# A change to a kernel

A Trainium2 kernel in raw Bass. Each change is traced through the code before it is run; then its result is given, and at the end why.

## The inputs

From the reference program:

~~~python
kernel_name = 'mk_decoder_preln_d2_seqx_r4_0f6842'
~~~

The reference program's inputs, by name, type and shape:

~~~text
x: float32 [32, 256, 256]
ctx_1024: float32 [32, 256, 256]
_lenS2: int32 [32]
L0_attn_wq: float32 [256, 256]
L0_attn_wk_a: float32 [64, 256]
L0_attn_wk_b: float32 [256, 64]
L0_attn_wv_a: float32 [64, 256]
L0_attn_wv_b: float32 [256, 64]
L0_attn_wo: float32 [256, 256]
L0_xattn_Wq: float32 [1024, 256]
L0_xattn_bq: float32 [1024]
L0_xattn_Wk: float32 [1024, 256]
L0_xattn_bk: float32 [1024]
L0_xattn_Wv: float32 [1024, 256]
L0_xattn_bv: float32 [1024]
L0_xattn_Wo: float32 [256, 1024]
L0_xattn_bo: float32 [256]
L0_ffn_w_router: float32 [256]
L0_ffn_W1: float32 [256, 1024]
L0_ffn_b1: float32 [1024]
L0_ffn_W2: float32 [1024, 256]
L0_ffn_b2: float32 [256]
L1_attn_Wq: float32 [256, 256]
L1_attn_bq: float32 [256]
L1_attn_Wk: float32 [256, 256]
L1_attn_bk: float32 [256]
L1_attn_Wv: float32 [256, 256]
L1_attn_bv: float32 [256]
L1_attn_Wo: float32 [256, 256]
L1_attn_bo: float32 [256]
L1_xattn_Wq: float32 [256, 256]
L1_xattn_Wk: float32 [256, 256]
L1_xattn_Wv: float32 [256, 256]
L1_xattn_Wo: float32 [256, 256]
L1_ffn_weight: float32 [256, 256]
L1_ffn_alpha: float32 [1]
L1_ffn_bias: float32 [256]
~~~

## The kernel

This version passes the check below. Parts that the changes do not touch are left out, as marked.

~~~python
import numpy as np
import concourse.bass as bass
from concourse import mybir
from contextlib import ExitStack
F32 = mybir.dt.float32
BF16 = mybir.dt.bfloat16
I32 = mybir.dt.int32
ALU = mybir.AluOpType
ACT = mybir.ActivationFunctionType
AX = mybir.AxisListType
P = 128
B, S, D = 32, 256, 256
H, HD = 16, 16
XD = 64
FF = 1024
NT = S // P
ND = D // P
HT = P // HD
PAIRS = H // 2
KEEP = int(S * (1.0 - 0.9))
CAP = S // 2
NJ, NU = 16, 16
QUADS = NJ // 2
EPS = 1e-5
BIG = 2.0 ** 100
# ... lines 26 to 29 left out
WEIGHTS = {
# ... lines 31 to 38 left out
    "wt": [P, ND, D], "alpha": [P, 1], "fbias": [P, D],
    "lower": [P, NT, S], "iota": [P, S], "groupq": [8, NJ * H * NU], "groupk": [8, NJ * H * NU],
    "keyid": [P, NT],
}
FIRST = list(WEIGHTS)[:12]
def runs(text):
# ... lines 45 to 61 stand in the diff
    with es:
        def sb(name, shape, dt=F32):
            return es.enter_context(nc.sbuf_tensor(name, shape, dt))
        def sem(name):
            return es.enter_context(nc.semaphore(name))
# ... lines 67 to 73 left out
        sbq2 = sb("sbq2", [P, 2, ND])
# ... lines 75 to 79 left out
        bankT, bankM, bankH = banks("bankT", 2), banks("bankM", 3), banks("bankH", 3)
# ... lines 81 to 83 left out
        xin = sb("xin", [P, NT, D])
        xa = sb("xa", [P, NT, D])
        x3b = sb("x3b", [P, NT, D])
        x4 = sb("x4", [P, NT, D])
        ctxA = sb("ctxA", [P, ND, S])
        ctxB = sb("ctxB", [P, ND, S])
        lnH, lnT, lnM = norm_buffers("lnH"), norm_buffers("lnT"), norm_buffers("lnM")
        def attention_buffers(p, ln):
            return dict(kT=sb(p + "kT", [P, ND, S]), q2=sb(p + "q2", [P, ND, 2, S]), va=sb(p + "va", [P, NT, H, 2 * HD]),
                        ot=sb(p + "ot", [P, 4, S]), on=ln["xn"], onT=ln["xT"], rd=sb(p + "rd", [P, 2, NT, HT]))
        bufM = attention_buffers("m_", lnM)
        bufM.update(nm=sb("m_nm", [P, NT, QUADS, 2]), res=sb("m_res", [P, NT, QUADS, 2]),
                    sp=sb("m_sp", [P, NT, 2, QUADS, 3], BF16), m3=sb("m_m3", [P, 2 * S], BF16),
                    pT=[sb(f"m_pT{k}", [P, 2, 2 * S]) for k in range(2)])
        latT = lnM["xn"][:, 0, :]
        bufT = attention_buffers("t_", lnT)
        bufT.update(nm=sb("t_nm", [P, H, NT]), pr=sb("t_pr", [P, 2, NT, S]), pt=sb("t_pt", [P, 2, NT, S]))
        sc = sb("sc", [P, 3, NT, S])
        wk = sb("wk", [P, 2, NT, S])
# ... lines 103 to 105 left out
        taken = sp_ = bufT["pr"]
# ... lines 107 to 132 left out
        lenb = sb("lenb", [P, 1], I32)
# ... lines 134 to 143 left out
        s_w = sem("first_weights_loaded")
        s_w2 = sem("other_weights_loaded")
        s_set = sem("setup_done")
# ... lines 147 to 152 stand in the diff
                self[name] = sem(name)
                return self[name]
        g = Signals()
        with nc.Block() as block:
            @block.sync
            def _(sp):
                for n in FIRST:
                    sp.dma_start(w[n][:], w_in[n]).then_inc(s_w, 16)
                sp.dma_start(xin[:], x_in[0]).then_inc(g["x_in"], 16)
                for n in WEIGHTS:
                    if n in w and n not in FIRST:
                        sp.dma_start(w[n][:], w_in[n]).then_inc(s_w2, 16)
                        others.append(n)
            @block.vector
            def _(dve):
# ... lines 168 to 176 left out
                for wt, ws, wide in ((w["wq0"], w["wq0s"], True), (w["wkb"], w["wkbs"], False)):
# ... lines 178 to 180 left out
                    nc.vector.tensor_tensor(wt[:], wt[:], cos, ALU.mult).then_inc(s_rope, 1)
                    nc.vector.tensor_tensor(ws[:], ws[:], sin, ALU.mult).then_inc(s_rope, 1)
                dve.wait_ge(s_rope, 4)
                nc.vector.tensor_tensor(w["wq0"][:], w["wq0"][:], w["wq0s"][:], ALU.add).then_inc(s_rope, 1)
                nc.vector.tensor_tensor(w["wkb"][:], w["wkb"][:], w["wkbs"][:], ALU.add).then_inc(s_rope, 1)
                nc.vector.tensor_copy(ident_b[:], w["ident"][:]).then_inc(s_set, 1)
                nc.vector.tensor_copy(sel_b[:], w["sel"][:]).then_inc(s_set, 1)
# ... lines 188 to 193 stand in the diff
            with nc.Block() as block:
                @block.sync
                def _(sp):
                    sp.wait_ge(s_w2, 16 * len(others))
                    sp.dma_start(xq_area[XD:XD + 8, :], w_in["groupq"]).then_inc(s_group, 16)
                    sp.dma_start(xk_area[XD:XD + 8, :], w_in["groupk"]).then_inc(s_group, 16)
                    sp.wait_ge(s_group, 32)
# ... lines 201 to 221 left out
        def ln_dve(dve, k, x, ln):
            for t in range(NT):
                nc.vector.bn_stats(ln["st"][:, t, :], x[:, t, :]).then_inc(g[f"ln{k}_stat"], 1)
            yield
            dve.wait_ge(g[f"ln{k}_stat"], 2)
            for t in range(NT):
                nc.vector.bn_aggr(ln["mv"][:, t, :], ln["st"][:, t, :]).then_inc(g[f"ln{k}_stat"], 1)
        def ln_pool(pool, k, ln):
            yield
            pool.wait_ge(g[f"ln{k}_stat"], 4)
            nc.gpsimd.tensor_scalar(ln["rs"][:], ln["mv"][:, :, 1], EPS, 1.0, ALU.add, ALU.mult).then_inc(g[f"ln{k}_stat"], 1)
            yield
            pool.wait_ge(g[f"ln{k}_stat"], 5)
            nc.gpsimd.tensor_tensor(ln["rs"][:], ln["rs"][:], half_neg[:], ALU.pow).then_inc(g[f"ln{k}_rstd"], 1)
        def ln_dve2(dve, k, x, ln):
            dve.wait_ge(g[f"ln{k}_rstd"], 1)
            for t in range(NT):
                nc.vector.tensor_scalar(ln["xn"][:, t, :], x[:, t, :], ln["mv"][:, t, 0:1], ln["rs"][:, t:t + 1],
                                        ALU.subtract, ALU.mult).then_inc(g[f"ln{k}_xn"], 1)
        def ln_pe(pe, k, ln, bank):
            yield
            pe.wait_ge(g[f"ln{k}_xn"], 2)
            for d in range(ND):
                for t in range(NT):
# ... lines 246 to 256 stand in the diff
                for d in range(ND):
                    last = nc.tensor.matmul(bank[:, e * S:(e + 1) * S], wt[:, d, e * P:(e + 1) * P], xT[:, d, :],
                                            start=(d == 0), stop=(d == ND - 1))
            last.then_inc(done, 1)
        def project_N(bank, xT, wt, done):
            for t in range(NT):
                for d in range(ND):
                    last = nc.tensor.matmul(bank[:, t * D:(t + 1) * D], xT[:, d, t * P:(t + 1) * P], wt[:, d, :],
                                            start=(d == 0), stop=(d == ND - 1))
            last.then_inc(done, 1)
        def strip(pr):
            return pr // 4, 32 * (pr % 4)
        def at_scores(n, b, bank, i, masked=False):
            m, t = i // 2, i % 2
            for x in range(2):
                if masked:
                    nc.tensor.matmul(bank[x][:], mask_lhs[:], mrow[:].rearrange("p t s -> p (t s)"), start=True, stop=False,
                                     skip_group_check=True)
            for j in range(2):
                for x in range(2):
                    e, r = strip(2 * m + x)
                    last = nc.tensor.matmul(bank[x][:, j * S:(j + 1) * S], b["q2"][r:r + 32, e, j, t * P:(t + 1) * P],
                                            b["kT"][r:r + 32, e, :], start=not masked, stop=True, skip_group_check=masked)
                    if j == 1:
                        last.then_inc(g[n + "_s"], 1)
# ... lines 282 to 319 left out
                nc.tensor.matmul(bank[x][:], sel_b[:, 2 * m + x, :], b["m3"][:], start=True, stop=False, skip_group_check=True)
            for x in range(2):
                e, r = strip(2 * m + x)
                nc.tensor.matmul(bank[x][:], b["kT"][r:r + 32, e, c * P:(c + 1) * P],
                                 b["q2"][r:r + 32, e].rearrange("p j s -> p (j s)"), start=False, stop=True,
                                 skip_group_check=True).then_inc(g[n + "_st"], 1)
        def exps_T(act, n, b, bank, i, bias=None):
            c = i % 2
            for x in range(2):
# ... lines 329 to 334 left out
                nc.scalar.activation(b["pT"][c][:, x, :], bank[x][:], ACT.Exp,
                                     bias=0.0 if bias is None else bias[:, c:c + 1]).then_inc(g[n + "_ex"], 1)
        def at_values_T(pe, n, b, bank, i):
# ... lines 338 to 340 left out
            if i == 4:
                pe.wait_ge(g[n + "_ot"], 1)
            for x in range(2):
                for j in range(2):
                    r = 32 * (2 * x + j)
                    last = nc.tensor.matmul(bank[r:r + 32, S * (m % 2):S * (m % 2 + 1)], b["va"][:, c, 4 * m + 2 * x + j, :],
                                            b["pT"][c][:, x, S * j:S * (j + 1)], start=(c == 0), stop=(c == 1))
            last.then_inc(g[n + "_pv"], 1)
        def at_copy_ot(act, n, b, bank, half):
# ... lines 350 to 359 stand in the diff
                                               b["pr"][:, u % 2, j, c * P:(c + 1) * P], w["ident"][:])
            last.then_inc(g[n + "_tr"], 1)
        def at_copy_pt(act, n, b, bank, u):
            yield
            act.wait_ge(g[n + "_tr"], u + 1)
            if u >= 2:
# ... lines 366 to 372 stand in the diff
                for x in range(2):
                    for j in range(2):
                        r = 32 * (2 * x + j)
                        last = nc.tensor.matmul(bank[r:r + 32, 0:P], b["va"][:, c, 4 * m + 2 * x + j, :],
                                                b["pt"][:, x, c, j * P:(j + 1) * P], start=(c == 0), stop=(c == NT - 1))
            last.then_inc(g[n + "_pv"], 1)
# ... lines 379 to 385 stand in the diff
            for half in range(2):
                for q in range(4):
                    to = 2 * (q % 2) + q // 2
                    last = nc.tensor.transpose(banks[half][:, to * P:(to + 1) * P],
                                               b["ot"][:, 2 * half + q // 2, (q % 2) * P:(q % 2 + 1) * P], w["ident"][:])
            last.then_inc(g[n + "_ott"], 1)
        def at_out_dve(dve, n, b, banks):
            yield
            dve.wait_ge(g[n + "_ott"], 1)
            view = lambda k: banks[k][:].rearrange("p (t h c) -> p t h c", t=NT, c=2 * HD)
            for half in range(2):
                nc.vector.reciprocal(b["rd"][:, half], view(half)[:, :, :, HD]).then_inc(g[n + "_rd"], 1)
            for half in range(2):
                yield
                dve.wait_ge(g[n + "_rd"], half + 1)
                nc.vector.tensor_tensor(b["on"][:, :, half * P:(half + 1) * P].rearrange("p t (h c) -> p t h c", c=HD),
                                        view(half)[:, :, :, 0:HD],
                                        b["rd"][:, half].unsqueeze(3).broadcast_to([P, NT, HT, HD]), ALU.mult).then_inc(g[n + "_on"], 1)
        def at_out_pe2(pe, n, b, bank):
            yield
            pe.wait_ge(g[n + "_on"], 2)
            for e in range(ND):
                for t in range(NT):
                    last = nc.tensor.transpose(bank[:, e * S + t * P:e * S + (t + 1) * P], b["on"][:, t, e * P:(e + 1) * P], w["ident"][:])
            last.then_inc(g[n + "_ont"], 1)
        def at_out_act(act, n, b, bank):
            yield
            act.wait_ge(g[n + "_ont"], 1)
            nc.scalar.activation(b["onT"][:].rearrange("p e s -> p (e s)"), bank[:], ACT.Copy).then_inc(g[n + "_onT"], 1)
        def copy_q2(act, b, bank, ready, done, bias=None):
            yield
            act.wait_ge(ready, 1)
            for j in range(2):
                if bias is None:
                    nc.scalar.activation(b["q2"][:, :, j, :], bank[:].rearrange("p (e s) -> p e s", e=ND), ACT.Identity,
                                         scale=w["hmask"][:, j:j + 1]).then_inc(done, 1)
                else:
                    for e in range(ND):
                        nc.scalar.activation(b["q2"][:, e, j, :], bank[:, e * S:(e + 1) * S], ACT.Identity,
                                             scale=w["hmask"][:, j:j + 1], bias=bias[:, j, e:e + 1]).then_inc(done, 1)
                        yield
        def copy_all(act, dst, bank, ready, done):
            yield
            act.wait_ge(ready, 1)
            nc.scalar.activation(dst[:].rearrange("p e s -> p (e s)"), bank[:], ACT.Copy).then_inc(done, 1)
        def copy_values(act, n, b, bank):
            yield
            act.wait_ge(g[n + "_v"], 1)
            nc.scalar.activation(b["va"][:, :, :, 0:HD], bank[:].rearrange("p (t h c) -> p t h c", t=NT, c=HD),
                                 ACT.Copy).then_inc(g[n + "_va"], 1)
# ... lines 436 to 445 stand in the diff
                    pe.wait_ge(g["hm_ev"], 4 * (k - 1))
                wt, src = (("xwv", ctxA), ("xwq", lnH["xT"]), ("xwk", ctxA))[which]
# ... lines 448 to 452 left out
                last.then_inc(g["hm_proj"], 1)
# ... lines 454 to 464 left out
            for s in range(QUADS + 3):
# ... lines 466 to 486 left out
                if s >= 3:
# ... lines 488 to 490 left out
                    for uh in range(2):
                        for jo in range(2):
                            i = jo * 2 + uh
# ... lines 494 to 501 stand in the diff
                                            xot[:, jp, 8 * t:8 * t + 8].rearrange("p h a b -> p (h a b)"),
                                            w["xwo"][:, jp, :], start=(jp == 0), stop=(jp == QUADS - 1))
# ... lines 504 to 536 left out
            nc.tensor.matmul(bankH[0][:, 0:D], ones[0:1, :], w["b2"][:], start=False, stop=True).then_inc(g["md_y"], 1)
            yield
            pe.wait_ge(g["md_yff"], 1)
# ... lines 540 to 546 stand in the diff
                bias = (w["xb"][:, 2], bq8, w["xb"][:, 1])[which]
                for hp in range(2):
                    yield
                    act.wait_ge(g["hm_proj"], k + 1)
                    if k == 8:
                        act.wait_ge(g["hm_vtr"], 4)
                    for o in range(2):
                        h = 4 * quad + 2 * hp + o
                        nc.scalar.activation(dst[0:XD, :, 8 * h:8 * h + 8].rearrange("p (j a) u -> p j a u", a=2),
                                             bankH[k % 2][o * XD:(o + 1) * XD, hp * S:(hp + 1) * S].rearrange("p (a u j) -> p j a u", a=2, j=NJ),
                                             ACT.Identity, bias=bias[:, h:h + 1],
                                             scale=(XD ** -0.5 if which == 1 else 1.0)).then_inc(g["hm_ev"], 1)
# ... lines 559 to 565 left out
            for s in range(QUADS + 3):
                if s >= 3:
# ... lines 568 to 570 left out
                    nc.scalar.activation(xpt[q % 2].rearrange("p g c -> p (g c)"), bankH[2][:], ACT.Copy).then_inc(g["hm_pt"], 1)
                if s < QUADS:
                    for i in range(4):
# ... lines 574 to 576 left out
                        nc.scalar.activation(xp[s % 3][:, i, :], bankH[s % 2][:, i * P:(i + 1) * P], ACT.Exp,
                                             bias=xnm[:, c:c + 1], accum_out=xrs[:, c:c + 1]).then_inc(g["hm_ex"], 1)
                if s >= 3:
                    q = s - 3
                    yield
                    act.wait_ge(g["hm_o"], q + 1)
# ... lines 583 to 588 stand in the diff
            nc.scalar.activation(srow[:], bankH[2][:, 0:S], ACT.Copy).then_inc(g["md_srow"], 1)
            yield
            act.wait_ge(g["md_e"], 2)
            nc.scalar.activation(gate[:], scol[:], ACT.Exp, scale=-1.0).then_inc(g["md_gate"], 1)
            yield
            act.wait_ge(g["md_sel"], 1)
            nc.scalar.activation(selT[:].rearrange("p d c -> p (d c)"), bankH[0][:, 0:D], ACT.Copy).then_inc(g["md_selT"], 1)
            yield
            act.wait_ge(g["md_ptr"], 1)
            nc.scalar.activation(pickT[:].rearrange("p d c -> p (d c)"), bankH[1][:, 0:D], ACT.Copy).then_inc(g["md_pickT"], 1)
            yield
            act.wait_ge(g["md_h"], 2)
            for k in range(2):
                for f in range(4):
                    nc.scalar.activation(hid[:, 4 * k + f, :], bankH[2 - k][:, f * P:(f + 1) * P], ACT.Gelu_apprx_tanh,
                                         bias=w["b1"][:, 4 * k + f:4 * k + f + 1]).then_inc(g["md_hid"], 1)
# ... lines 605 to 613 stand in the diff
            for s in range(QUADS + 1):
                if s < QUADS:
# ... lines 616 to 619 left out
                if s >= 1:
                    q = s - 1
# ... lines 622 to 629 stand in the diff
            yield from ln_dve(dve, 2, xa, lnH)
            yield
            ln_dve2(dve, 2, xa, lnH)
# ... lines 633 to 646 left out
            for t in range(NT):
                yield
                dve.wait_ge(g["md_e"], 3 + t)
                nc.vector.tensor_scalar(pick[:, t, :], w["iota"][:, 0:CAP], rank[:, t:t + 1], None, ALU.is_equal).then_inc(g["md_e"], 1)
            yield
            dve.wait_ge(g["md_gate"], 1)
            nc.vector.tensor_scalar(gate1[:], gate[:], 1.0, None, ALU.add).then_inc(g["md_e"], 1)
# ... lines 654 to 658 left out
            dve.wait_ge(g["md_xh"], 1)
            dve.wait_ge(g["md_e"], 8)
# ... lines 661 to 670 stand in the diff
            for q in range(QUADS):
                yield
                pool.wait_ge(g["hm_rr"], q + 1)
                if q == 2:
# ... lines 675 to 738 stand in the diff
                for t in range(NT):
                    nc.scalar.activation(b["pr"][:, u % 2, t, :], sp_[:, u % 2, t, :], ACT.Exp,
                                         bias=b["nm"][:, u, t:t + 1]).then_inc(g["spa_ex"], 1)
# ... lines 742 to 767 stand in the diff
                n0 = link.n
                for r in range(ROUNDS):
                    if r:
                        yield
                    for t in range(NT):
                        if r:
                            link.wait(n0 + 2 * NT * r - NT + 1 + t)
                        top = m8[:, k, r, t, :] if r < ROUNDS - 1 else m8_last[:, k, t, 7:15]
                        link.inc(nc.vector.max(top, src[:, t, :]))
                    for t in range(NT):
                        link.wait(n0 + 2 * NT * r + 1 + t)
                        take = m8[:, k, r, t, :] if r < ROUNDS - 1 else m8_last[:, k, t, 0:8]
                        m = nc.vector.match_replace(out=wk[:, k, t, :], in_to_replace=take, in_values=src[:, t, :], imm_value=-BIG)
                        if r == ROUNDS - 1 and t == NT - 1:
                            m.then_inc(g["sp_top"], 1)
# ... lines 783 to 809 stand in the diff
                yield
# ... lines 811 to 827 left out
        def scalar_at(act, n, bias=None):
# ... lines 829 to 836 left out
        def vector_at(dve, n):
            for u in range(2 * PAIRS):
                yield from scores_max(dve, n, bufM, bankM, u)
            yield from at_out_dve(dve, n, bufM, bankM)
        def tensor_c(pe):
# ... lines 842 to 847 stand in the diff
            yield
# ... lines 849 to 859 left out
        def scalar_c(act):
            yield from copy_all(act, bufM["kT"], bankM[0], g["crs_k"], g["crs_kT"])
            yield from copy_values(act, "crs", bufM, bankM[1])
            yield from ln_act(act, 4, lnM, bankM[2])
            yield from copy_q2(act, bufM, bankM[0], g["crs_q"], g["crs_qT"])
            yield from scalar_at(act, "crs", keymask)
            yield from ln_act(act, 5, lnM, bankM[1])
# ... lines 867 to 872 stand in the diff
            link(nc.vector.tensor_copy(lenf[:], lenb[:]))
            nc.vector.tensor_scalar(mrow[0:1], w["iota"][0:1, :].unsqueeze(1).broadcast_to([1, NT, S]), lenf[0:1, 0:1], NEG,
                                    ALU.is_ge, ALU.mult).then_inc(g["mask_row"], 1)
            nc.vector.tensor_scalar(keymask[:], w["keyid"][:], lenf[:, 0:1], NEG, ALU.is_ge, ALU.mult).then_inc(g["mask_row"], 1)
# ... lines 877 to 889 left out
        def pool_c(pool):
            yield from ln_pool(pool, 4, lnM)
            yield from shift_split(pool, "crs", bufM)
            yield from ln_pool(pool, 5, lnM)
            yield
            pool.wait_ge(g["ln5_xn"], 2)
            nc.gpsimd.tensor_tensor(x4[:], x4[:], w["fbias"][:].unsqueeze(1).broadcast_to([P, NT, D]), ALU.add).then_inc(g["lin_xb"], 1)
        def tensor_m(pe):
# ... lines 898 to 901 left out
            for d in range(ND):
                last = nc.tensor.matmul(bankM[1][:, 0:S], w["wlat"][:, d, :], lnM["xT"][:, d, :], start=(d == 0), stop=(d == ND - 1))
            last.then_inc(g["lat_ps"], 1)
# ... lines 905 to 912 stand in the diff
            for t in range(NT):
                last = nc.tensor.matmul(bankM[1][:, t * D:(t + 1) * D], latT[:, t * P:(t + 1) * P], w["wvb"][:], start=True, stop=True)
# ... lines 915 to 917 left out
            pe.wait_ge(g["mla_onT"], 1)
# ... lines 919 to 925 stand in the diff
            yield from copy_q2(act, b, bankM[0], g["mla_q"], g["mla_qT"])
            yield from copy_all(act, b["kT"], bankM[2], g["mla_k"], g["mla_kT"])
            yield from copy_values(act, "mla", b, bankM[1])
# ... lines 929 to 937 stand in the diff
            yield from vector_at(dve, "mla")
            yield
            add_rows(dve, xin, bankM[0], xin, g["mla_y"], g["mla_x"])
        def pool_m(pool):
            yield from ln_pool(pool, 0, lnM)
            yield from shift_split(pool, "mla", bufM)
        mode = {}
        def chain(eng, name):
            def link(ins):
                link.inc(ins)
                link.wait(link.n)
            def inc(ins):
                link.n += 1
                ins.then_inc(g[name], 1)
                return ins
            def wait(v):
                eng.wait_ge(g[name], v)
            link.n = 0
            link.inc = inc
# ... lines 957 to 1016 stand in the diff
    i = {k: np.asarray(v) for k, v in inp.items()}
    rows = lambda a, n=P: c(a.reshape(a.shape[0] // n, n, a.shape[1]).transpose(1, 0, 2))
    swap = np.arange(D) ^ 1
# ... lines 1020 to 1029 left out
    u8 = np.tile(np.arange(8), 2 * NJ * H)
# ... lines 1031 to 1056 left out
def declare(nc, nb):
    ext = lambda n, s, dt, k="ExternalInput": nc.dram_tensor(n, tuple(s), dt, kind=k).ap()
    w_in = {n: ext("w_" + n, s, F32) for n, s in WEIGHTS.items()}
    x_in = ext("x_in", (nb, P, NT, D), F32)
    ctx_in = ext("ctx_in", (nb, P, ND, S), F32)
    lens_in = ext("lens_in", (nb, P, 1), I32)
# ... lines 1063 to 1069 left out
    arrays.update(x_in=x, ctx_in=ctx, lens_in=lens)
# ... lines 1071 to 1075 left out
~~~

## The check

Each version is built for the chip and then run in the instruction-level simulator with its race detector on. The run must end, and the outputs must be finite and agree with the reference within bounds. A version can fail by a data race, a semaphore race, a deadlock, NaN or inf, wrong values, a read of memory that it has not written, or a refusal by the build. The simulator fills memory that was never written with NaN and refuses most reads of bytes that still belong to an earlier tile.

## Change 1, to the kernel above

~~~diff
--- before.py
+++ after.py
@@ -45,17 +45,18 @@
     return "".join(t[0] * int(t[1:] or 1) for t in text.split())
 ORDER = {
     "pe": runs("""
-        t h c m h2 c t h2 t h t h t h2 c h2 t h2 c h2 t h c h2 t c t h c t h c h c t c h2 c t h c t2 h2 c h c3 t c2 h2 c2 h c2 t c h2 t c3 t
-        h c2 h2 c t h c3 h t h t h t h3 c t h m c t m2 t h m t h m2 t m2 h m t h m h m t h6 m t h2 m h t m4 t m2 t m3 t m5 t m t m t m t m t"""),
+        m g u c u g m u m2 u m2 g u m g u m u m g m u g m g m u g2 m g2 u m g u g2 m g u m2 g h m u m2 u m2 u m h2 u m3 u m u m2 u m u t m2
+        t c t2 c t h2 t h c h3 t h4 t c h3 t c h2 t c h2 c2 h c t c h2 c h t c t c h2 c2 h t c2 h2 c2 h t c2 h2 c h t c3 h2 c2 t c t h c t c
+        h c t h t h2 c h c h"""),
     "act": runs("""
-        t h c m h4 c2 t h3 t7 h4 t h t h3 c h2 t h t h2 t h c h t3 h3 t h3 t h t h t2 h3 t h4 t3 h4 t h t h4 t h t2 h c3 h2 t c2 h3 t c2 t2
-        h2 c2 h2 t c2 h2 t c3 h t h4 c2 t2 h c2 t h c t h2 t h t h c h t h t h t h t h t h t h c t4 m t m4 t h t2 h t h t4 h2 t h t m t2 h t
-        m2 t3 m2 t m2 t m2 t2 m2 t m3 t2 m2 t m2 t m t m t"""),
+        m g u c u2 m u m u m3 u3 g u g u g u2 g2 u3 g u m u m2 u2 m2 g h u3 m2 u m2 u2 m2 u m3 u h2 u h2 m2 u m3 u t m t c2 t7 c h2 t2 h3 c
+        h6 t2 h5 t h t2 h4 t h12 t h4 t2 h t3 h2 c h3 t c2 h2 c2 h4 c2 h t h c2 h4 c2 h t2 c3 h5 c2 t3 c2 t h c h t2 h2 t h2 c h t2 h t h2 c
+        h2"""),
     "dve": runs("""
-        t h c m t h t h c t h c3 t12 c2 t2 c2 t h c2 t h c2 t h c2 h t c2 t c2 h2 t c2 t2 h2 t3 h t4 h2 t4 h2 t2 h2 t c3 t h t2 c t c t c t
-        c t m t m t m t2 h t c h t h2 m2 t m2 h2 m2 h2 m2 h3 m2 t m2 t2 m2 t m2 t3 h2 t2 h t6 m3 t3 m t"""),
+        m g u c m2 u m u4 g u g u g u m2 g u m2 u2 m2 u g2 m2 g5 m2 u3 m2 u g u m2 u m2 u6 g u8 g h u3 m3 u t4 m c h c2 h c h t10 c2 t3 c2
+        t3 c2 h2 c2 t c2 h3 c4 t c2 h2 t5 h2 t2 h4 t4 h2 t4 c3 h c5"""),
     "pool": runs("""
-        t h c m t h t h t h c2 t10 h t2 h c t3 h t h t h t3 h t3 h t h t2 c2 t3 c t m2 t2 h3 t6 m t10"""),
+        m g u c m2 u4 g2 u4 g h u8 m u16 t4 c2 h3 t16 h2 c h t4 h t4 h2 t4 h t4 h c3"""),
 }
 def program(nc, x_in, ctx_in, lens_in, w_in, out):
     es = ExitStack()
@@ -147,6 +148,7 @@
         s_sum = sem("weight_sum_ready")
         s_rope = sem("rotated")
         s_group = sem("group_rows_loaded")
+        s_stored = sem("output_stored")
         others = []
         class Signals(dict):
             def __missing__(self, name):
@@ -188,6 +190,7 @@
                 dve.wait_ge(s_set, 2)
                 nc.vector.memset(mask_lhs[0:1, :], 1.0).then_inc(s_set, 1)
                 dve.wait_ge(s_rope, 6)
+                dve.wait_ge(g["x_in"], 16)
                 dve.wait_ge(s_set, 11)
         def setup_rest():
             n0 = 11
@@ -246,11 +249,9 @@
                     last = nc.tensor.transpose(bank[:, d * S + t * P:d * S + (t + 1) * P],
                                                ln["xn"][:, t, d * P:(d + 1) * P], w["ident"][:])
             last.then_inc(g[f"ln{k}_tr"], 1)
-        def ln_act(act, k, ln, bank, free=None):
+        def ln_act(act, k, ln, bank):
             yield
             act.wait_ge(g[f"ln{k}_tr"], 1)
-            if free is not None:
-                act.wait_ge(free, 1)
             nc.scalar.activation(ln["xT"][:].rearrange("p d s -> p (d s)"), bank[:], ACT.Copy).then_inc(g[f"ln{k}_xT"], 1)
         def project_T(bank, wt, xT, done):
             for e in range(ND):
@@ -350,10 +351,10 @@
             yield
             act.wait_ge(g[n + "_pv"], 4 * (half + 1))
             nc.scalar.activation(b["ot"][:, 2 * half:2 * half + 2].rearrange("p c s -> p (c s)"), bank[:], ACT.Copy).then_inc(g[n + "_ot"], 1)
-        def at_transpose(pe, n, b, bank, u):
+        def at_transpose(pe, n, b, bank, u, end):
             yield
             pe.wait_ge(g[n + "_ex"], 2 * (u + 1))
-            pe.wait_ge(g["sp_sc"], min(H, 2 * (u // 2 + 1) + u % 2 + 1))
+            pe.wait_ge(g["sp_sc"], min(end, 2 * (u // 2 + 1) + u % 2 + 1))
             for c in range(NT):
                 for j in range(2):
                     last = nc.tensor.transpose(bank[:, (2 * c + j) * P:(2 * c + j + 1) * P],
@@ -366,7 +367,7 @@
                 act.wait_ge(g[n + "_pv"], u // 2)
             nc.scalar.activation(b["pt"][:, u % 2].rearrange("p c s -> p (c s)"), bank[:], ACT.Copy).then_inc(g[n + "_pt"], 1)
         def at_values(pe, n, b, bank, i):
-            m, t = i // 2, i % 2
+            m = (i + PAIRS // 2) % PAIRS // 2
             yield
             pe.wait_ge(g[n + "_pt"], 2 * i + 2)
             for c in range(NT):
@@ -379,7 +380,8 @@
         def at_copy_step(act, n, b, bank, i):
             yield
             act.wait_ge(g[n + "_pv"], i + 1)
-            nc.scalar.activation(b["ot"][:].rearrange("p c s -> p (c s)")[:, i * P:(i + 1) * P], bank[:, 0:P], ACT.Copy).then_inc(g[n + "_ot"], 1)
+            k = (i + PAIRS // 2) % PAIRS
+            nc.scalar.activation(b["ot"][:].rearrange("p c s -> p (c s)")[:, k * P:(k + 1) * P], bank[:, 0:P], ACT.Copy).then_inc(g[n + "_ot"], 1)
         def at_out_pe1(pe, n, b, banks, copies):
             yield
             pe.wait_ge(g[n + "_ot"], copies)
@@ -436,10 +438,14 @@
         def add_rows(dve, out, bank, rows, ready, done):
             dve.wait_ge(ready, 1)
             nc.vector.tensor_tensor(out[:].rearrange("p t d -> p (t d)"), bank[:], rows[:].rearrange("p t d -> p (t d)"), ALU.add).then_inc(done, 1)
-        def tensor_h(pe):
+        def tensor_h1(pe):
             for k in range(12):
                 which, quad = k // 4, k % 4
                 yield
+                if k == 0:
+                    pe.wait_ge(g["ctxA_in"], 16)
+                    if mode["h2"]:
+                        pe.wait_ge(g["md_x3"], 2)
                 if k == 4:
                     pe.wait_ge(g["ln1_xT"], 1)
                 if k >= 2:
@@ -494,8 +500,8 @@
                             last = nc.tensor.matmul(bankH[2][jo * XD:(jo + 1) * XD, uh * P:(uh + 1) * P],
                                                     xv[:, 4 * q + i, :], xpt[q % 2][:, i, :], start=True, stop=True)
                     last.then_inc(g["hm_o"], 1)
-            yield
-            pe.wait_ge(g["hm_ot"], QUADS)
+        def tensor_h2(pe):
+            yield
             for t in range(NT):
                 for jp in range(QUADS):
                     last = nc.tensor.matmul(bankH[0][:, t * D:(t + 1) * D],
@@ -540,7 +546,7 @@
             for t in range(NT):
                 last = nc.tensor.matmul(bankH[2][:, t * D:(t + 1) * D], pickT[:, t, :], yff[:], start=True, stop=True)
             last.then_inc(g["md_u"], 1)
-        def scalar_h(act):
+        def scalar_h1(act):
             for k in range(12):
                 which, quad = k // 4, k % 4
                 dst = (xvT, xqT, xkT)[which]
@@ -583,6 +589,7 @@
                     for uh in range(2):
                         a = nc.scalar.activation(xot[:, q, :, uh, :], bankH[2][:, uh * P:(uh + 1) * P].rearrange("p (h u) -> p h u", u=8), ACT.Copy)
                     a.then_inc(g["hm_ot"], 1)
+        def scalar_h2(act):
             yield from ln_act(act, 2, lnH, bankH[1])
             yield
             act.wait_ge(g["md_sps"], 1)
@@ -605,9 +612,10 @@
             yield
             act.wait_ge(g["md_y"], 1)
             nc.scalar.activation(yff[:], bankH[0][:, 0:D], ACT.Copy).then_inc(g["md_yff"], 1)
-        def vector_h(dve):
-            link = chain(dve, "dveH")
-            yield
+        def vector_h1(dve):
+            yield
+            if mode["m"]:
+                dve.wait_ge(g["mla_x"], 1)
             yield from ln_dve(dve, 1, xin, lnH)
             yield
             ln_dve2(dve, 1, xin, lnH)
@@ -622,8 +630,9 @@
                     yield
                     dve.wait_ge(g["hm_ex"], 4 * q + 4)
                     nc.vector.reciprocal(xrr[:, 4 * q:4 * q + 4], xrs[:, 4 * q:4 * q + 4]).then_inc(g["hm_rr"], 1)
-            yield
-            dve.wait_ge(g["hm_xb"], 1)
+        def vector_h2(dve):
+            link = chain(dve, "dveH")
+            yield
             add_rows(dve, xa, bankH[0], xa, g["hm_y"], g["hm_x2"])
             yield
             dve.wait_ge(g["hm_x2"], 1)
@@ -661,10 +670,10 @@
             for t in range(NT):
                 nc.vector.scalar_tensor_tensor(xa[:, t, :], bankH[2][:, t * D:(t + 1) * D], gate2[:, t:t + 1], xa[:, t, :],
                                                ALU.mult, ALU.add).then_inc(g["md_x3"], 1)
-        def pool_h(pool):
+        def pool_h1(pool):
             yield from ln_pool(pool, 1, lnH)
             yield
-            if mode["t"]:
+            if mode["t1"]:
                 pool.wait_ge(g["ln3_xn"], 2)
                 pool.wait_ge(g["sp_xb"], 1)
             nc.gpsimd.tensor_tensor(xa[:], xin[:], w["xbo"][:].unsqueeze(1).broadcast_to([P, NT, D]), ALU.add).then_inc(g["hm_xb"], 1)
@@ -675,64 +684,63 @@
                     pool.wait_ge(g["hm_proj"], 8)
                 nc.gpsimd.tensor_tensor(xp[q % 3], xp[q % 3],
                                         xrr[:, 4 * q:4 * q + 4].unsqueeze(2).broadcast_to([P, 4, P]), ALU.mult).then_inc(g["hm_pn"], 1)
+        def pool_h2(pool):
             yield from ln_pool(pool, 2, lnH)
             yield
             pool.wait_ge(g["ln2_xn"], 2)
             nc.gpsimd.tensor_tensor(xa[:], xa[:], lnH["xn"][:], ALU.add).then_inc(g["md_xh"], 1)
-        def tensor_t(pe):
+        HALF = PAIRS // 2
+        def tensor_heads(pe, first):
             b = bufT
+            for i in range(first, first + HALF):
+                if i == first:
+                    yield
+                    if first:
+                        pe.wait_ge(g["spa_kT"], 2)
+                        pe.wait_ge(g["spa_va"], 1)
+                    at_scores("spa", b, bankT, (i + HALF) % PAIRS)
+                if i + 1 < first + HALF:
+                    yield
+                    if i == first:
+                        pe.wait_ge(g["sp_sc"], 2 * i + 2)
+                    else:
+                        pe.wait_ge(g["spa_ot"], i)
+                    at_scores("spa", b, bankT, (i + 1 + HALF) % PAIRS)
+                for x in range(2):
+                    yield from at_transpose(pe, "spa", b, bankT[x], 2 * i + x, 2 * first + H // 2)
+                yield from at_values(pe, "spa", b, bankT[0], i)
+        def tensor_t2(pe):
+            b = bufT
+            yield from tensor_heads(pe, 0)
+            yield from at_out_pe1(pe, "spa", b, bankT, HALF)
+            yield from at_out_pe2(pe, "spa", b, bankT[0])
+            yield
+            pe.wait_ge(g["spa_onT"], 1)
+            project_N(bankT[1], b["onT"], w["swo"], g["spa_y"])
+        def tensor_t1(pe):
             yield from ln_pe(pe, 3, lnT, bankT[0])
             yield
             pe.wait_ge(g["ln3_xT"], 1)
             project_T(bankT[0], w["swq"], lnT["xT"], g["spa_q"])
+            yield
+            if mode["t2"]:
+                pe.wait_ge(g["spa_x"], 1)
             project_T(bankT[1], w["swk"], lnT["xT"], g["spa_k"])
             yield
             pe.wait_ge(g["spa_qT"], 4)
             project_N(bankT[0], lnT["xT"], w["swv"], g["spa_v"])
-            yield
-            pe.wait_ge(g["spa_kT"], 2)
-            pe.wait_ge(g["spa_va"], 1)
-            at_scores("spa", b, bankT, 0)
-            for i in range(PAIRS):
-                if i + 1 < PAIRS:
-                    yield
-                    if i == 0:
-                        pe.wait_ge(g["sp_sc"], 2)
-                    else:
-                        pe.wait_ge(g["spa_ot"], i)
-                    at_scores("spa", b, bankT, i + 1)
-                for x in range(2):
-                    yield from at_transpose(pe, "spa", b, bankT[x], 2 * i + x)
-                yield from at_values(pe, "spa", b, bankT[0], i)
-            yield from at_out_pe1(pe, "spa", b, bankT, PAIRS)
-            yield from at_out_pe2(pe, "spa", b, bankT[0])
-            yield
-            pe.wait_ge(g["spa_onT"], 1)
-            project_N(bankT[1], b["onT"], w["swo"], g["spa_y"])
-        def scalar_t(act):
+            yield from tensor_heads(pe, HALF)
+        def raw(act, u, first):
+            yield
+            act.wait_ge(g["spa_s"], u + 1)
+            if u >= first + 3:
+                act.wait_ge(g["sp_mul"], u - 2)
+            nc.scalar.activation(sc[:, u % 3].rearrange("p t s -> p (t s)"), bankT[u % 2][:], ACT.Copy).then_inc(g["sp_sc"], 1)
+        def scalar_heads(act, first):
             b = bufT
-            yield from ln_act(act, 3, lnT, bankT[0])
-            yield from copy_q2(act, b, bankT[0], g["spa_q"], g["spa_qT"], bias=sbq2)
-            for e in range(ND):
-                yield
-                act.wait_ge(g["spa_k"], 1)
-                nc.scalar.activation(b["kT"][:, e, :], bankT[1][:, e * S:(e + 1) * S], ACT.Identity,
-                                     bias=w["sbk"][:, e:e + 1]).then_inc(g["spa_kT"], 1)
-            def raw(u):
-                yield
-                act.wait_ge(g["spa_s"], u + 1)
-                if u >= 3:
-                    act.wait_ge(g["sp_mul"], u - 2)
-                nc.scalar.activation(sc[:, u % 3].rearrange("p t s -> p (t s)"), bankT[u % 2][:], ACT.Copy).then_inc(g["sp_sc"], 1)
-            for u in range(3):
-                yield from raw(u)
-            for u in range(H):
-                yield
-                act.wait_ge(g["sp_top"], u + 1)
-                if u >= 2:
-                    act.wait_ge(g["spa_tr"], u - 1)
-                nc.scalar.activation(taken[:, u % 2].rearrange("p t s -> p (t s)"), wk[:, u % 2].rearrange("p t s -> p (t s)"),
-                                     ACT.Relu, bias=-1.0, scale=-2.0 / BIG).then_inc(g["sp_tk"], 1)
+            for u in range(first, first + 3):
+                yield from raw(act, u, first)
+            for u in range(first, first + H // 2):
                 yield
                 act.wait_ge(g["sp_mul"], u + 1)
                 act.wait_ge(g["spa_nm"], u + 1)
@@ -742,26 +750,27 @@
                 yield from at_copy_pt(act, "spa", b, bankT[u % 2], u)
                 if u % 2 == 1:
                     yield from at_copy_step(act, "spa", b, bankT[0], u // 2)
-                if u + 3 < H:
-                    yield from raw(u + 3)
-            yield from at_out_act(act, "spa", b, bankT[0])
-        def vector_t(dve):
+                if u + 3 < first + H // 2:
+                    yield from raw(act, u + 3, first)
+        def scalar_t2(act):
+            yield from scalar_heads(act, 0)
+            yield from at_out_act(act, "spa", bufT, bankT[0])
+        def scalar_t1(act):
             b = bufT
-            link = chain(dve, "dveT")
-            yield
-            yield from ln_dve(dve, 3, xa, lnT)
-            yield
-            ln_dve2(dve, 3, xa, lnT)
-            yield
-            dve.wait_ge(g["spa_v"], 1)
-            nc.vector.tensor_tensor(b["va"][:, :, :, 0:HD], bankT[0][:].rearrange("p (t h c) -> p t h c", t=NT, c=HD),
-                                    w["sbv"][:].rearrange("p (h c) -> p h c", c=HD).unsqueeze(1).broadcast_to([P, NT, H, HD]),
-                                    ALU.add).then_inc(g["spa_va"], 1)
-            for u in range(H):
+            yield from ln_act(act, 3, lnT, bankT[0])
+            yield from copy_q2(act, b, bankT[0], g["spa_q"], g["spa_qT"], bias=sbq2)
+            for e in range(ND):
+                yield
+                act.wait_ge(g["spa_k"], 1)
+                nc.scalar.activation(b["kT"][:, e, :], bankT[1][:, e * S:(e + 1) * S], ACT.Identity,
+                                     bias=w["sbk"][:, e:e + 1]).then_inc(g["spa_kT"], 1)
+            yield from scalar_heads(act, H // 2)
+        def vector_heads(dve, first, link):
+            for u in range(first, first + H // 2):
                 k = u % 2
                 yield
                 dve.wait_ge(g["sp_sc"], u + 1)
-                if u >= 2:
+                if u >= first + 2:
                     dve.wait_ge(g["sp_tk"], u - 1)
                     dve.wait_ge(g["sp_nm"], u - 1)
                 src = sc[:, u % 3]
@@ -783,27 +792,53 @@
                         else:
                             link.inc(m)
                     src = wk[:, k]
-            yield from at_out_dve(dve, "spa", b, bankT)
-            yield
-            dve.wait_ge(g["sp_xb"], 1)
-            if mode["c"]:
-                dve.wait_ge(g["stored"], 16)
+        def vector_t2(dve, link):
+            yield from vector_heads(dve, 0, link)
+            yield from at_out_dve(dve, "spa", bufT, bankT)
+            yield
+            dve.wait_ge(g["len_in"], 16)
             add_rows(dve, x4, bankT[1], x3b, g["spa_y"], g["spa_x"])
-        def pool_t(pool):
+        def vector_t1(dve, link):
             b = bufT
-            yield from ln_pool(pool, 3, lnT)
-            yield
-            nc.gpsimd.tensor_tensor(x3b[:], xa[:], w["sbo"][:].unsqueeze(1).broadcast_to([P, NT, D]), ALU.add).then_inc(g["sp_xb"], 1)
-            for u in range(H):
+            yield
+            dve.wait_ge(g["md_x3"], 2)
+            yield from ln_dve(dve, 3, xa, lnT)
+            yield
+            if mode["t2"]:
+                dve.wait_ge(g["spa_ont"], 1)
+            ln_dve2(dve, 3, xa, lnT)
+            yield
+            dve.wait_ge(g["spa_v"], 1)
+            nc.vector.tensor_tensor(b["va"][:, :, :, 0:HD], bankT[0][:].rearrange("p (t h c) -> p t h c", t=NT, c=HD),
+                                    w["sbv"][:].rearrange("p (h c) -> p h c", c=HD).unsqueeze(1).broadcast_to([P, NT, H, HD]),
+                                    ALU.add).then_inc(g["spa_va"], 1)
+            yield from vector_heads(dve, H // 2, link)
+        def pool_heads(pool, first):
+            b = bufT
+            for u in range(first, first + H // 2):
                 yield
                 pool.wait_ge(g["sp_top"], u + 1)
                 nc.gpsimd.tensor_scalar(mx0[:, u, :], m8[:, u % 2, 0, :, 0], 0.0, -1.0, ALU.max, ALU.mult).then_inc(g["sp_nm"], 1)
                 yield
+                if u >= first + 2:
+                    pool.wait_ge(g["spa_tr"], u - 1)
+                nc.gpsimd.tensor_scalar(taken[:, u % 2], wk[:, u % 2], -BIG, 1.0, ALU.is_equal, ALU.mult).then_inc(g["sp_tk"], 1)
+                yield
                 pool.wait_ge(g["sp_nm"], u + 1)
                 nc.gpsimd.tensor_copy(b["nm"][:, u, :], mx0[:, u, :]).then_inc(g["spa_nm"], 1)
                 yield
                 pool.wait_ge(g["sp_tk"], u + 1)
                 nc.gpsimd.tensor_tensor(sp_[:, u % 2], taken[:, u % 2], sc[:, u % 3], ALU.mult).then_inc(g["sp_mul"], 1)
+        def pool_t2(pool):
+            yield from pool_heads(pool, 0)
+        def pool_t1(pool):
+            yield from ln_pool(pool, 3, lnT)
+            yield
+            pool.wait_ge(g["md_x3"], 2)
+            if mode["t2"]:
+                pool.wait_ge(g["spa_x"], 1)
+            nc.gpsimd.tensor_tensor(x3b[:], xa[:], w["sbo"][:].unsqueeze(1).broadcast_to([P, NT, D]), ALU.add).then_inc(g["sp_xb"], 1)
+            yield from pool_heads(pool, H // 2)
         def tensor_at(pe, n, masked):
             b = bufM
             for i in range(8):
@@ -842,6 +877,8 @@
             b = bufM
             yield
             pe.wait_ge(g["ctxB_in"], 16)
+            if mode["m"]:
+                pe.wait_ge(g["mla_x"], 1)
             project_T(bankM[0], w["cwk"], ctxB, g["crs_k"])
             project_N(bankM[1], ctxB, w["cwv"], g["crs_v"])
             yield from ln_pe(pe, 4, lnM, bankM[2])
@@ -867,6 +904,9 @@
         def vector_c(dve):
             link = chain(dve, "dveC")
             yield
+            dve.wait_ge(g["spa_x"], 1)
+            if mode["m"]:
+                dve.wait_ge(g["mla_x"], 1)
             yield from ln_dve(dve, 4, x4, lnM)
             yield
             dve.wait_ge(g["len_in"], 16)
@@ -905,8 +945,6 @@
             project_T(bankM[0], w["wq0"], lnM["xT"], g["mla_q"])
             yield
             pe.wait_ge(g["latT"], 1)
-            if mode["c"]:
-                pe.wait_ge(g["lin_o"], 1)
             for e in range(ND):
                 last = nc.tensor.matmul(bankM[2][:, e * S:(e + 1) * S], w["wkb"][:, e * P:(e + 1) * P], latT, start=True, stop=True)
             last.then_inc(g["mla_k"], 1)
@@ -919,7 +957,7 @@
             project_N(bankM[0], b["onT"], w["wo0"], g["mla_y"])
         def scalar_m(act):
             b = bufM
-            yield from ln_act(act, 0, lnM, bankM[0], free=g["lin_y"] if mode["c"] else None)
+            yield from ln_act(act, 0, lnM, bankM[0])
             yield
             act.wait_ge(g["lat_ps"], 1)
             nc.scalar.activation(latT, bankM[1][:, 0:S], ACT.Copy).then_inc(g["latT"], 1)
@@ -929,9 +967,6 @@
             yield from scalar_at(act, "mla")
         def vector_m(dve):
             yield
-            dve.wait_ge(g["x_in"], 16)
-            if mode["c"]:
-                dve.wait_ge(g["ln5_tr"], 1)
             yield from ln_dve(dve, 0, xin, lnM)
             yield
             ln_dve2(dve, 0, xin, lnM)
@@ -957,60 +992,74 @@
             link.wait = wait
             return link
         END = object()
+        LETTERS = dict(m="m", g="h2", h="h1", u="t2", t="t1", c="c")
         def woven(name, eng, streams):
             for letter in ORDER[name]:
-                if letter in streams:
-                    next(streams[letter], END)
-        def one_pass(m=None, h=None, t=None, c=None, loaded=False):
-            there = {k: v is not None for k, v in (("m", m), ("h", h), ("t", t), ("c", c))}
+                if LETTERS[letter] in streams:
+                    next(streams[LETTERS[letter]], END)
+        T2_COUNTS = dict(spa_s=8, sp_sc=8, sp_top=8, sp_nm=8, sp_tk=8, spa_nm=8, sp_mul=8, spa_ex=16, spa_tr=8, spa_pt=8, spa_pv=4, spa_ot=4)
+        def one_pass(m=None, h1=None, h2=False, t2=False, t1=False, c=None, more=None):
+            there = dict(m=m is not None, h2=h2, t2=t2, t1=t1, h1=h1 is not None, c=c is not None)
             mode.update(there)
-            streams = lambda **all: {k: v for k, v in all.items() if there[k]}
+            def present(**parts):
+                return {n: p for n, p in parts.items() if there[n]}
             with nc.Block() as block:
                 @block.sync
                 def _(sp):
+                    if h1 is not None:
+                        sp.dma_start(ctxA[:], ctx_in[h1]).then_inc(g["ctxA_in"], 16)
                     if c is not None:
+                        sp.wait_ge(s_stored, 16)
+                        sp.sem_clear(s_stored)
                         sp.dma_start(ctxB[:], ctx_in[c]).then_inc(g["ctxB_in"], 16)
                         sp.dma_start(lenb[:], lens_in[c]).then_inc(g["len_in"], 16)
-                    if m is not None:
-                        if h is not None:
-                            sp.wait_ge(g["hm_xb"], 1)
-                            sp.wait_ge(g["ln1_xn"], 2)
-                        if not loaded:
-                            sp.dma_start(xin[:], x_in[m]).then_inc(g["x_in"], 16)
-                        if h is not None:
-                            sp.wait_ge(g["hm_proj"], 12)
-                        sp.dma_start(ctxA[:], ctx_in[m]).then_inc(g["ctxA_in"], 16)
-                        sp.wait_ge(g["ctxA_in"], 16)
+                    elif t1:
+                        sp.dma_start(lenb[:], lens_in[0]).then_inc(s_stored, 16)
+                    if t1 and not t2:
+                        for n, units in T2_COUNTS.items():
+                            sp.sem_inc(g[n], units)
+                    if more is not None:
+                        sp.wait_ge(g["hm_xb"], 1)
+                        sp.wait_ge(g["ln1_xn"], 2)
+                        sp.dma_start(xin[:], x_in[more]).then_inc(g["x_in"], 16)
                     if c is not None:
                         sp.wait_ge(g["lin_o"], 1)
-                        sp.dma_start(out[c], x4[:]).then_inc(g["stored"], 16)
-                        sp.wait_ge(g["stored"], 16)
+                        sp.dma_start(out[c], x4[:]).then_inc(s_stored, 16)
+                        if not t1:
+                            sp.wait_ge(s_stored, 16)
+                    if more is not None:
+                        sp.wait_ge(g["x_in"], 16)
                 @block.tensor
                 def _(pe):
-                    woven("pe", pe, streams(t=tensor_t(pe), h=tensor_h(pe), c=tensor_c(pe), m=tensor_m(pe)))
+                    woven("pe", pe, present(m=tensor_m(pe), h2=tensor_h2(pe), h1=tensor_h1(pe),
+                                          t2=tensor_t2(pe), t1=tensor_t1(pe), c=tensor_c(pe)))
                 @block.scalar
                 def _(act):
-                    woven("act", act, streams(t=scalar_t(act), h=scalar_h(act), c=scalar_c(act), m=scalar_m(act)))
+                    woven("act", act, present(m=scalar_m(act), h2=scalar_h2(act), h1=scalar_h1(act),
+                                          t2=scalar_t2(act), t1=scalar_t1(act), c=scalar_c(act)))
                 @block.vector
                 def _(dve):
-                    woven("dve", dve, streams(t=vector_t(dve), h=vector_h(dve), c=vector_c(dve), m=vector_m(dve)))
+                    link = chain(dve, "dveT")
+                    woven("dve", dve, present(m=vector_m(dve), h2=vector_h2(dve), h1=vector_h1(dve),
+                                          t2=vector_t2(dve, link), t1=vector_t1(dve, link), c=vector_c(dve)))
                 @block.gpsimd
                 def _(pool):
-                    woven("pool", pool, streams(t=pool_t(pool), h=pool_h(pool), c=pool_c(pool), m=pool_m(pool)))
+                    woven("pool", pool, present(m=pool_m(pool), h2=pool_h2(pool), h1=pool_h1(pool),
+                                          t2=pool_t2(pool), t1=pool_t1(pool), c=pool_c(pool)))
             with nc.Block() as block:
                 @block.sync
                 def _(sp):
                     sp.sem_clear(range(min(s.num for s in g.values()), max(s.num for s in g.values()) + 1))
         nb = out.shape[0]
-        one_pass(m=0, loaded=True)
+        one_pass(m=0)
         setup_rest()
-        one_pass(m=1, h=0)
-        one_pass(m=2, h=1, t=0)
+        one_pass(h1=0, more=1)
+        one_pass(m=1, h1=1, h2=True, t1=True, more=2)
         with nc.Fori(0, nb - 3) as i:
-            one_pass(m=i + 3, h=i + 2, t=i + 1, c=i)
-        one_pass(h=nb - 1, t=nb - 2, c=nb - 3)
-        one_pass(t=nb - 1, c=nb - 2)
-        one_pass(c=nb - 1)
+            one_pass(m=i + 2, h1=i + 2, h2=True, t2=True, t1=True, c=i, more=i + 3)
+        one_pass(m=nb - 1, h1=nb - 1, h2=True, t2=True, t1=True, c=nb - 3)
+        one_pass(h2=True, t2=True, t1=True, c=nb - 2)
+        one_pass(t2=True, c=nb - 1)
 def layouts(inp):
     c = lambda a: np.ascontiguousarray(a)
     f = np.float32
~~~

### Trace

1. Hunks in order.
- `ORDER`: new letters m, g, h, u, t, c with new interleavings.
- `s_stored`: a new semaphore outside `g`.
- Setup: DVE gains the `x_in` wait.
- `ln_act`: loses `free`.
- `at_transpose` (`end`), `at_values`, `at_copy_step`: head pairs rotated by four.
- `tensor_h`, `scalar_h`, `vector_h`, `pool_h`: cut into h1 and h2, with waits on `ctxA_in`, `md_x3`, `mla_x`.
- The t stream: cut into t1 (units 8..15) and t2 (units 0..7). `sp_tk` moves from ScalarE to GpSimd.
- c and m: c waits on `mla_x` and `spa_x`; m loses its waits on c.
- `one_pass`: new loads, stores and `T2_COUNTS` increments; new pass list.

2. Pass list. Pass 1 has h1=0. Pass 2 has m=1, h1=1, h2 and t1 on item 0. Loop trip i has m=h1=i+2, h2 and t1 on i+1, t2 and c on i, and loads i+3. The last trip, i=nb-4, loads nb-1. The tail passes do m/h1=nb-1 with c=nb-3, then h2/t1=nb-1 with c=nb-2, then t2 with c=nb-1. Each item meets m, h1, h2, t1, t2, c in that order.

3. Rotation. t1 runs i=4..7: `at_scores(..., (i + HALF) % PAIRS)` gives 0..3, `at_values` uses m=0,0,1,1, and `at_copy_step` writes k=0..3. t2 in the next pass runs i=0..3 on pairs 4..7, with k=4..7. So `ot` is complete when t2's `at_out_pe1` waits `spa_ot` >= 4. The first loop pass finds `ot`, `q2`, `kT` and `va` filled by pass 2's t1.

4. Can t1 overwrite what t2 still reads? In the PE order every u stands before the first t that does work. `q2`, `kT` and `va` are written after `spa_q`, `spa_k` and `spa_v`, which PE raises after t2's scores and values; the Trainium skill (TensorE page) says MATMULs complete in program order. `lnT["xn"]` is `on`: `dve.wait_ge(g["spa_ont"], 1)` guards it. `xT` is `onT`: its write waits `ln3_tr`, after t2's last projection. `bankT[1]` is still read by the final add, and `pe.wait_ge(g["spa_x"], 1)` precedes the `swk` projection. `bankT[0]` was read by ScalarE before `spa_onT`, which PE awaited. `x3b` is overwritten after `spa_x`. These close.

5. Ring buffers at the t2/t1 seam. At u=8 Pool writes `taken[:, 0]` without `spa_tr`, since `u >= first + 2` is false. Its `sp_top` >= 9 comes from DVE after `sp_sc` >= 9, after `spa_s` >= 9, and PE made that after t2's transposes. `sc[2]` at u=8 was last read at u=5; ScalarE has already passed `sp_mul` >= 8. `wk[0]` at u=8 was read by Pool at u=6, which that same chain orders. Within a half, u=10 waits `sp_tk` >= 9 and `sp_nm` >= 9; u=15 in `at_transpose` gives min(16, 18)=16, and t2's u=7 gives min(8, 10)=8.

6. New Pool operation: `wk == -BIG`, times 1.0. `match_replace` puts `imm_value=-BIG`, so the result is 1 where taken and 0 elsewhere. The old Relu gave 2-1=1 there. All operands are SBUF, so the ban on GpSimd in PSUM is kept.

7. Pass 2 has t1 without t2, so SP adds `T2_COUNTS`. Against t2's real counts: `spa_s` 4x2=8, `spa_ex` 8x2=16, `spa_pv` 4, `spa_ot` 4, the rest 8. They agree. Could a wait be met by the wrong increments, since SP and the engines add to one semaphore unordered? t1 waits for `spa_s` >= 9, and PE adds at most 8, so the 8 from SP must be among them. With SP early, 9 means PE's first; with SP late, the value reaches 9 only with PE's already done. `at_copy_pt` at u=8 waits `spa_pv` >= 4: PE's first addition there needs `spa_pt` >= 10, which follows this very copy, so only SP's 4 can meet it. `spa_ot` >= 5 likewise needs both. The waits mean the same on either arrival order; what remains is how strictly the detector treats two incrementers.

8. Store and `s_stored`. Pass 2 loads `lenb` with +16; the first loop pass waits 16, clears on the same queue, then issues `ctxB` and `lenb`. The store of `x4` adds 16 and is left in flight if t1 is present. The next pass's writer of `x4` has `dve.wait_ge(g["len_in"], 16)`, issued behind SP's wait. The last pass waits for its own store. `s_stored` is made before any `g` name; with numbers handed out in order the ranged clear stays above it.

9. h1 beside h2. The pe lists place g's work before h's; k=0 waits `md_x3` >= 2 and `ctxA_in`. `xa` is rewritten by `pool_h1` after `ln3_xn` >= 2 and `sp_xb`, so t1's reads are over. `xin` is reloaded after `hm_xb` and `ln1_xn`; SP waits `x_in` at the pass end. Removed `hm_ot` and `hm_xb` waits belong to the previous pass and its barrier. In setup DVE waits `x_in` before that block ends. Aliases among the h buffers are left out.

10. c beside m. Both use `bufM` and `bankM`. `tensor_c` waits `mla_x`, as does `vector_c`; `mla_x` follows the last read of `bankM[0]` and of `onT`. `vector_c` waits `spa_x` before reading `x4`.

11. Orders. `tensor_t2` has 5+4+4+3+3=19 yields, needing 20 calls; the pe list holds 20 u. ScalarE: 3+16+4+5+1=29, needing 30; the list holds 30. Pool: 32 yields, 33 calls, 1+4+4+8+16=33. For deadlock: PE k=4 needs `ln1_xT`, hence `mla_x`; PE finishes its m segments before that h, and the dve list puts its last m before h's work. DVE's `len_in` wait hangs only on SP's earlier store. No cycle appears.

12. The riskiest new access is t2's write of `x4` against the store still in flight; the `len_in` wait behind SP's `s_stored` wait closes it. The two-incrementer semaphores of pass 2 are the leftover doubt, along with unprinted aliases. The forecast is that the version passes.

Verdict before the run: it passes the check (chance of passing: 77 in 100).

### Result

The version passed the check. It also gave the right result on a Trainium2 chip.

## Why change 1 passed

A near version deadlocked:

~~~text
DeadlockException: Deadlock detected!
simulate(): machine quiescent with 5 timeline(s) still parked — deadlock:
  The program has branches, so an instruction said to be still to come may never run.
  Core 0: ACT is stuck at I-337 (EventSemaphore, just before kernel.py:241): plan_mark (Sem108) is 0 and must be >= 1000. Nothing found on this core adds to it.
  Core 0: PL is stuck at I-497 (EventSemaphore, just before kernel.py:221): plan_mark (Sem108) is 0 and must be >= 1000. Nothing found on this core adds to it.
  Core 0: PE is stuck at I-139 (EventSemaphore, just before kernel.py:235): plan_mark (Sem108) is 0 and must be >= 1000. Nothing found on this core adds to it.
[cut]
~~~

From that version to this one (the hunks that bear on the fault; one other is left out):

~~~diff
--- before.py
+++ after.py
@@ -44,5 +44,19 @@
 def runs(text):
     return "".join(t[0] * int(t[1:] or 1) for t in text.split())
-ORDER = {}
+ORDER = {
+    "pe": runs("""
+        m g u c u g m u m2 u m2 g u m g u m u m g m u g m g m u g2 m g2 u m g u g2 m g u m2 g h m u m2 u m2 u m h2 u m3 u m u m2 u m u t m2
+        t c t2 c t h2 t h c h3 t h4 t c h3 t c h2 t c h2 c2 h c t c h2 c h t c t c h2 c2 h t c2 h2 c2 h t c2 h2 c h t c3 h2 c2 t c t h c t c
+        h c t h t h2 c h c h"""),
+    "act": runs("""
+        m g u c u2 m u m u m3 u3 g u g u g u2 g2 u3 g u m u m2 u2 m2 g h u3 m2 u m2 u2 m2 u m3 u h2 u h2 m2 u m3 u t m t c2 t7 c h2 t2 h3 c
+        h6 t2 h5 t h t2 h4 t h12 t h4 t2 h t3 h2 c h3 t c2 h2 c2 h4 c2 h t h c2 h4 c2 h t2 c3 h5 c2 t3 c2 t h c h t2 h2 t h2 c h t2 h t h2 c
+        h2"""),
+    "dve": runs("""
+        m g u c m2 u m u4 g u g u g u m2 g u m2 u2 m2 u g2 m2 g5 m2 u3 m2 u g u m2 u m2 u6 g u8 g h u3 m3 u t4 m c h c2 h c h t10 c2 t3 c2
+        t3 c2 h2 c2 t c2 h3 c4 t c2 h2 t5 h2 t2 h4 t4 h2 t4 c3 h c5"""),
+    "pool": runs("""
+        m g u c m2 u4 g2 u4 g h u8 m u16 t4 c2 h3 t16 h2 c h t4 h t4 h2 t4 h t4 h c3"""),
+}
 def program(nc, x_in, ctx_in, lens_in, w_in, out):
     es = ExitStack()
@@ -979,22 +993,15 @@
             return link
         END = object()
-        def both(*parts):
-            for part in parts:
-                yield from part
-        plan_mark = sem("plan_mark")
+        LETTERS = dict(m="m", g="h2", h="h1", u="t2", t="t1", c="c")
         def woven(name, eng, streams):
-            for si, (letter, st) in enumerate(streams.items()):
-                k = 0
-                while True:
-                    eng.wait_ge(plan_mark, 1000 * (si + 1) + k)
-                    if next(st, END) is END:
-                        break
-                    k += 1
+            for letter in ORDER[name]:
+                if LETTERS[letter] in streams:
+                    next(streams[LETTERS[letter]], END)
+        T2_COUNTS = dict(spa_s=8, sp_sc=8, sp_top=8, sp_nm=8, sp_tk=8, spa_nm=8, sp_mul=8, spa_ex=16, spa_tr=8, spa_pt=8, spa_pv=4, spa_ot=4)
         def one_pass(m=None, h1=None, h2=False, t2=False, t1=False, c=None, more=None):
             there = dict(m=m is not None, h2=h2, t2=t2, t1=t1, h1=h1 is not None, c=c is not None)
             mode.update(there)
-            def streams(**parts):
-                return {letter: both(*(p for n, p in group.items() if there[n])) for letter, group in parts.items()
-                        if any(there[n] for n in group)}
+            def present(**parts):
+                return {n: p for n, p in parts.items() if there[n]}
             with nc.Block() as block:
                 @block.sync
@@ -1009,4 +1016,7 @@
                     elif t1:
                         sp.dma_start(lenb[:], lens_in[0]).then_inc(s_stored, 16)
+                    if t1 and not t2:
+                        for n, units in T2_COUNTS.items():
+                            sp.sem_inc(g[n], units)
                     if more is not None:
                         sp.wait_ge(g["hm_xb"], 1)
~~~

The break shown lies in how `woven` lays the parts on the engine queues. `woven` pulls each part with `next(streams[LETTERS[letter]], END)`, so an engine's queue holds exactly what `ORDER` lays out, and no wait may need work placed later in a circle. Letters of absent parts are skipped, and `woven` itself adds no wait.

The near version had `ORDER = {}` and a `woven` that put `eng.wait_ge(plan_mark, 1000 * (si + 1) + k)` before every segment. The message shows ACT, PL and PE parked on plan_mark at 0, needing 1000, with "Nothing found on this core adds to it". 1000 is the value for `si = 0`, `k = 0`, so each of these engines stopped before a first segment. The rule, from the code and the message, is that a wait needs a reachable increment.

The same rule covers a second place. In the pass with t1 and no t2, PE raises `spa_s` only 8 times, while ScalarE's first wait is 9. `sp.sem_inc(g[n], units)` supplies the missing 8. The near version lacked this line too, but its run stopped on plan_mark, so that second hang is not run.

The trace in hindsight. The forecast was right. Step 7 holds: the `T2_COUNTS` totals recount as 8, 16 for `spa_ex`, and 4 for `spa_pv` and `spa_ot`. The first t1 waits on these semaphores need SP's share and the engine's, except `spa_pv` >= 4 in `at_copy_pt`, which SP's 4 alone meet. Step 11's counts also hold: 20, 30 and 33 calls against 20, 30 and 33 letters u. 

Step 11's "No cycle appears" did not count the DVE list, whose rounds partly rest on unprinted lines. Step 8 assumed semaphore numbers in creation order, and step 9 left aliases open. The result settles the two-incrementer doubt with the race detector and shows no hang or reported race; the chip run gave the right result.

To carry over. When a kernel's parts are split across passes and interleaved by a fixed order, check for every pass that each wait value can be reached by increments present in that pass, or by those of an earlier pass on a semaphore that is not cleared in between (as `s_stored` here), including the first pass where an earlier part is absent.
